# A change to a kernel

A Trainium2 kernel in raw Bass. Each change is traced through the code before it is run; then its result is given, and at the end why.

## The inputs

The reference program's inputs, by name, type and shape:

~~~text
x: float32 [2, 64, 64, 128]
L0_conv_w_qkv: float32 [128, 384]
L0_conv_b_qkv: float32 [384]
L0_conv_rpb: float32 [4, 13, 13]
L0_conv_w_proj: float32 [128, 128]
L0_conv_b_proj: float32 [128]
L1_attn_W: float32 [384, 128]
L1_attn_b: float32 [384]
L1_ffn_W: float32 [128, 128]
L1_ffn_V: float32 [128, 128]
L1_ffn_gamma: float32 [128]
L1_ffn_beta: float32 [128]
~~~

## The kernel

This version passes the check below. Parts that the changes do not touch are left out, as marked.

~~~python
import concourse.bass as bass
from concourse import mybir
from contextlib import ExitStack
def neighborhood_attention_linear_attention_rnn_kernel(
    nc: bass.Bass,
    x: bass.AP,
    w_qkv: bass.AP,
    b_qkv: bass.AP,
    rpb: bass.AP,
    w_proj: bass.AP,
    b_proj: bass.AP,
    attn_w: bass.AP,
# ... lines 13 to 22 left out
):
# ... lines 24 to 32 left out
    SCALE = HD ** -0.5
# ... lines 34 to 36 left out
    NT = B * T // 128
# ... lines 38 to 52 left out
    G = 512
# ... lines 54 to 56 left out
    TG = G // 128
# ... lines 58 to 69 left out
    def wait(e, s, value):
        if not isinstance(value, int) or value > 0:
            e.wait_ge(s, value)
    with ExitStack() as whole:
# ... lines 74 to 77 left out
        def sem(name):
            return whole.enter_context(nc.semaphore(name))
# ... lines 80 to 88 left out
        ln_std = sb("ln_std", [128, NT])
        ln_mean = sb("ln_mean", [128, NT])
        ln_rstd = sb("ln_rstd", [128, NT])
        weights1 = sb("weights1", [128, 5, C])
        weights1_t = sb("weights1_t", [128, 5, C])
        attn_wt, ffn_wt, v_t = weights1_t[:, 0:3, :], weights1_t[:, 3, :], weights1_t[:, 4, :]
        attn_bqk = sb("attn_bqk", [128, 2])
        attn_bv = sb("attn_bv", [128, C])
        tri = sb("tri", [128, 128])
        gamma_c = sb("gamma_c", [128, 1])
        beta_c = sb("beta_c", [128, 1])
        weights1_in = sem("weights1_in")
        weights1_turned = sem("weights1_turned")
        weights1_ready = sem("weights1_ready")
        x_tok = x.rearrange("b h w c -> (b h w) c").rearrange("(t p) c -> p t c", p=128)
        out_tok = out.rearrange("b h w c -> (b h w) c").rearrange("(t p) c -> p t c", p=128)
        t_tok = t_map.rearrange("(t p) c -> p t c", p=128)
        t_chunks = t_map.rearrange("(b p s) c -> p b s c", p=CH, s=L)
        out_chunks = out.rearrange("b h w c -> (b h w) c").rearrange("(b p s) c -> p b s c", p=CH, s=L)
        t_stored = [sem(f"t_stored{b}") for b in range(B)]
        chunked_in = [sem(f"chunked_in{b}") for b in range(B)]
        PARTS = [(slice(0, NT - 3 * TG), slice(NT - 3 * TG, NT))] * 2
        ln_step = [sem(f"ln_step{i}") for i in range(2)]
        ln_root = [sem(f"ln_root{i}") for i in range(2)]
        LN_STEPS = 9
        def layernorm_moments(dve, norm, part):
            step, before, t = ln_step[norm], part * LN_STEPS, PARTS[norm][part]
            me, mo = ln_stats[:, t, 1], ln_stats[:, t, 4]
            se, so = ln_stats[:, t, 2], ln_stats[:, t, 5]
            diff, mean, var = ln_diff[:, t], ln_mean[:, t], ln_var[:, t]
            nc.vector.tensor_tensor(diff, me, mo, ALU.subtract).then_inc(step, 1)
            nc.vector.tensor_tensor(mean, me, mo, ALU.add).then_inc(step, 1)
            nc.vector.tensor_tensor(var, se, so, ALU.add).then_inc(step, 1)
            dve.wait_ge(step, before + 3)
            nc.vector.tensor_tensor(diff, diff, diff, ALU.mult).then_inc(step, 1)
            nc.vector.tensor_scalar(var, var, 1.0 / C, LN_EPS, ALU.mult, ALU.add).then_inc(step, 1)
            nc.vector.tensor_scalar(mean, mean, 0.5, None, ALU.mult).then_inc(step, 1)
# ... lines 126 to 136 stand in the diff
            layernorm_moments(dve, norm, part)
            layernorm_scales(dve, norm, part)
        def layernorm_scalar(act, norm, part):
            t = PARTS[norm][part]
            act.wait_ge(ln_step[norm], part * LN_STEPS + 7)
            nc.scalar.activation(ln_std[:, t], ln_var[:, t], ACT.Sqrt).then_inc(ln_root[norm], 1)
        states = sb("states", [128, L, COLS])
        den = sb("den", [128, TG])
        key_place = sb("key_place", [128, B * HP * WP])
        VT = 4
        value_place = sb("value_place", [128, VT * TG * NH * (HD + 1)])
        with ExitStack() as layer0:
            sb = tensors(layer0)
            q_map = states[:].rearrange("p s c -> p (s c)").rearrange("p (j h c) -> p j h c", j=NB, c=QC)
            k_map = key_place[:].rearrange("p (b h w) -> p b h w", b=B, h=HP)
            bias_tab = sb("bias_tab", [128, 3, 2, NH, KEYS])
            wp = sb("wp", [128, C])
            bp = sb("bp", [128, C])
            VS = 2
            v_rest = sb("v_rest", [NH * REST, VS, NB, VC])
            v_tok = value_place[:].rearrange("p (s t c) -> p s t c", s=VT, t=TG)
            v_stored = [[sem(f"v_stored{b}{i}") for i in range(4)] for b in range(B)]
            v_border_set = sem("v_border_set")
            v_cleared = sem("v_cleared")
            bp_in = sem("bp_in")
            wp_in = sem("wp_in")
            q_now = sb("q_now", [128, 2, NB, Q])
            k_now = sb("k_now", [128, 2, KR, WP])
            q_placed = sem("q_placed")
            k_placed = sem("k_placed")
            x_place = sb("x_place", [128, T])
            PROBS = 4 * NH * KEYS
            probs = x_place[:, 0:PROBS].rearrange("p (n g h k) -> p n g h k", n=2, g=2, h=NH)
            negmax = x_place[:, PROBS:PROBS + 4 * NH].rearrange("p (n g h) -> p n g h", n=2, g=2)
            AFTER = PROBS + 4 * NH
# ... lines 172 to 187 left out
            def score(pe, n, s):
                pe.wait_ge(wp_in, 16)
                wait(pe, biased[1], BIASED * (n + 1))
                pe.wait_ge(k_placed, n + 2)
                pe.wait_ge(q_placed, n + 2)
                for g in range(2):
                    for j in range(GBL):
                        at = g * GBL + j
                        for h in range(NH):
                            hd = slice(h * HD, (h + 1) * HD)
# ... lines 198 to 202 left out
            def bias(n):
                r = n % SB
                rows = 0 if r == 0 else 2 if r == SB - 1 else 1
                for g in range(2):
                    for h in range(NH):
                        nc.vector.tensor_tensor_reduce(
                            out=probs[:, n % 2, g, h, :], in0=ps_s[h][:, g * KEYS:(g + 1) * KEYS],
                            in1=bias_tab[:, rows, g, h, :], scale=-1.0, scalar=3.0e38,
                            op0=ALU.add, op1=ALU.min,
                            accum_out=negmax[:, n % 2, g, h:h + 1]).then_inc(biased[h // 2], BIASED // 4)
            def exponential(act, n, g, heads):
                for h in heads:
                    act.wait_ge(biased[h // 2], n * BIASED + (g * 2 + h % 2 + 1) * (BIASED // 4))
                    last = nc.scalar.activation(probs[:, n % 2, g, h, :], probs[:, n % 2, g, h, :], ACT.Exp,
                                                bias=negmax[:, n % 2, g, h:h + 1], scale=-1.0)
# ... lines 218 to 255 left out
            with ExitStack() as stage:
# ... lines 257 to 311 left out
                def load_sync(sp):
# ... lines 313 to 328 left out
                    sp.sem_inc(v_in[1], BIASED)
# ... lines 330 to 341 left out
                def load_gpsimd(pool):
# ... lines 343 to 348 left out
                    for b in range(B):
                        for edge in (slice(0, PAD), slice(HP - PAD, HP)):
                            nc.gpsimd.memset(k_map[:, b, edge, :], 0.0).then_inc(k_border_set, 1)
                        for edge in (slice(0, PAD), slice(WP - PAD, WP)):
# ... lines 353 to 375 left out
                    for r in range(3):
                        for c in range(2):
                            nc.gpsimd.tensor_tensor(bias_tab[:, r, c, 1:NH],
                                                    bias_tab[:, r, c, 0:1].broadcast_to([128, NH - 1, KEYS]),
                                                    toeplitz[:, 1:NH], ALU.add).then_inc(bias_built, 1)
# ... lines 381 to 387 left out
                    nc.gpsimd.tensor_tensor(bias_tab[:, :, :, 0].rearrange("p r c k -> p (r c) k"),
                                            bias_tab[:, :, :, 0].rearrange("p r c k -> p (r c) k"),
                                            toeplitz[:, 0:1].broadcast_to([128, 6, KEYS]), ALU.add)\
                        .then_inc(bias_built, 1)
                    pool.sem_inc(gathered, 2)
                    for g in range(2):
                        gather(pool, 0, g)
                def load_tensor(pe):
# ... lines 396 to 402 left out
                    def turn_to(g, bank):
                        to = bank[:].rearrange("p (i n) -> p n i", i=TG)
# ... lines 405 to 423 left out
                    def in_order(bank):
                        return bank[:].rearrange("p (n i) -> p i n", i=TG)
# ... lines 426 to 482 left out
                def load_scalar(act):
# ... lines 484 to 490 left out
                    def queries(g):
# ... lines 492 to 495 left out
                        nc.scalar.activation(q_map[:, :, g * GR:(g + 1) * GR, :].rearrange("p j h c -> p h j c"),
                                             pr_q[:].rearrange("p (h j c) -> p h j c", j=NB, c=QC), ACT.Identity,
                                             bias=bqk_n[:, b, 0:1], scale=SCALE).then_inc(q_out, 1)
                    def keys(g):
                        b, r = g // GB, PAD + g % GB * GR
                        act.wait_ge(qk_mm, g * 2 + 2)
                        nc.scalar.activation(k_map[:, b, r:r + GR, PAD:PAD + W],
                                             pr_k[:].rearrange("p (h w) -> p h w", w=W), ACT.Identity,
                                             bias=bqk_n[:, b, 1:2]).then_inc(k_out, 1)
# ... lines 505 to 510 left out
                    def load_weights(g):
# ... lines 512 to 518 left out
                        if g == 2:
                            nc.scalar.dma_start(attn_bqk[:, 0:1], column(attn_b[0:C])).then_inc(weights1_in, 16)
                            nc.scalar.dma_start(attn_bqk[:, 1:2], column(attn_b[C:2 * C])).then_inc(weights1_in, 16)
# ... lines 522 to 528 left out
                    act.sem_inc(exponentiated[0], 1)
                    act.sem_inc(exponentiated[1], 1)
                    nc.scalar.preload_act_table(ACT.Sqrt)
# ... lines 532 to 535 left out
                    for g in range(NG):
                        if g == 6:
                            root(1)
                            nc.scalar.preload_act_table(ACT.Exp)
# ... lines 540 to 548 left out
                def load_vector(dve):
# ... lines 550 to 556 left out
                    def moments_of(b):
                        dve.wait_ge(gn_stats, (b + 1) * GB)
                        at, one = b * GN_STEPS, slice(b, b + 1)
# ... lines 560 to 565 left out
                        nc.vector.tensor_tensor(moments[:, b, 1:2], moments[:, b, 1:2], gsq[:, one], ALU.add)\
                            .then_inc(gn_step, 1)
                    def scales(b):
                        at, one = b * GN_STEPS, slice(b, b + 1)
# ... lines 570 to 574 left out
                        nc.vector.tensor_scalar(gshift[:, one], group[:, b, 1:2], GN_EPS, None, ALU.add)\
# ... lines 576 to 580 left out
                        nc.vector.reciprocal(gscale[:, one], gstd[:, one]).then_inc(gn_step, 1)
# ... lines 582 to 591 left out
                    def biases(b):
                        dve.wait_ge(bias_mm, b + 1)
                        dve.wait_ge(bv_in, 16 * 3)
                        nc.vector.tensor_tensor(bqk_n[:, b, :], ps_g[:, 2:4], bqk[:], ALU.add).then_inc(folded, 1)
                        nc.vector.tensor_tensor(bv_n[:, b, :], ps_g[:, C:2 * C], bv[:], ALU.add).then_inc(folded, 1)
# ... lines 597 to 599 left out
                    def values(g):
# ... lines 601 to 604 left out
                        nc.vector.tensor_tensor(
# ... lines 606 to 608 left out
                            .broadcast_to([128, TG, NH, HD]), ALU.add).then_inc(v_out, 1)
# ... lines 610 to 619 left out
                    for g in range(NG):
# ... lines 621 to 630 left out
                        if g == NG - 5 or g == NG - 3:
# ... lines 632 to 634 left out
                            bias(n)
# ... lines 636 to 662 left out
        with ExitStack() as stage:
# ... lines 664 to 681 left out
            apart = sb("apart", [1, 1], i32)
            one_state = sb("one_state", [128, B])
            one_step = sb("one_step", [128, CH])
            one_out = sb("one_out", [128, C])
            parts = states[:].rearrange("p s c -> p (s c)")
            z = parts[:, 0:2 * G].rearrange("p (s t c) -> p s t c", s=2, t=TG)
            z_t = parts[:, 2 * G:4 * G].rearrange("p (s c) -> p s c", s=2)
            expo, relu, qk_t = [parts[:, i * 4 * G:(i + 1) * 4 * G].rearrange("p (s m c) -> p s m c", s=2, m=2)
                                for i in range(1, 4)]
            VO = TG * (C + 1)
            v_one = value_place[:, 0:2 * VO].rearrange("p (s t c) -> p s t c", s=2, t=TG)
            weights = value_place[:, 2 * VO:2 * VO + 2 * G].rearrange("p (s t c) -> p s t c", s=2, t=TG)
            KV = 2 * (TG + 1) * (C + 1)
            kv = key_place[:, 0:KV].rearrange("p (s t c) -> p s t c", s=2, t=TG + 1)
            k_tok, zn = [key_place[:, KV + i * 2 * G:KV + (i + 1) * 2 * G].rearrange("p (s t c) -> p s t c", s=2, t=TG)
                         for i in range(2)]
            warm, latest = [key_place[:, KV + 4 * G + i * 2 * COLS:KV + 4 * G + (i + 1) * 2 * COLS]
                            .rearrange("p (b i c) -> p b i c", b=B, i=2) for i in range(2)]
            z_shift = ln_diff
            POOL_GROUPS = 4
            ps_z = ps_s[2][:].rearrange("p (t c) -> p t c", c=128)
            ps_q, ps_k = ps_s[3], ps_key[0][:].rearrange("p t c -> p (t c)")
            ps_v = ps_key[1]
            ps_w = ps_o[:].rearrange("p (t c) -> p t c", c=128)
            ps_kv = pr_q[:]
            ps_n, ps_last = ps_s[0], ps_s[1]
            ps_a = [bank[:].rearrange("p (t c) -> p t c", c=128) for bank in (ps_q, ps_k)]
            ps_x = [bank[:].rearrange("p t c -> p (t c)") for bank in (ps_v, ps_z)]
            ps_r = [[ps_w[:, 0, :], ps_kv[:, 0:CH]], [ps_n[:, 0:CH], ps_last[:, 0:CH]]]
            ps_wn, ps_1 = ps_x[0][:, 0:C], ps_x[1]
            ps_begin = ps_w[:, 1, 0:1]
            assert WARM % 2 == 0
            one_set = sem("one_set")
            z_ready = sem("z_ready")
            z_turned = sem("z_turned")
# ... lines 717 to 722 stand in the diff
            k_ready = sem("k_ready")
            v_made = sem("v_made")
            v_ready = sem("v_ready")
            k_turned = sem("k_turned")
            k_out2 = sem("k_out2")
            w_made = sem("w_made")
            w_masked = sem("w_masked")
            kv_made = sem("kv_made")
            kv_zeroed = sem("kv_zeroed")
            kv_step = sem("kv_step")
            n_made = sem("n_made")
            den_ready = sem("den_ready")
            res_ready = sem("res_ready")
            stats_ready = sem("stats_ready")
            KVC = C + 1
            def kv_bank(t):
                return ps_kv[:, t * KVC:(t + 1) * KVC] if t < 3 else ps_last[:, 0:KVC]
            def n_bank(t):
                return ps_n[:, t * KVC:(t + 1) * KVC] if t < 3 else ps_last[:, KVC:2 * KVC]
            def steps(e, ahead, step, between=None):
                ahead()
                step(0, 0)
                step(1, 1)
                for b in range(B):
                    if b and between:
                        between()
                    with e.Fori(b * GB // 2 + (b == 0), (b + 1) * GB // 2 - (b == B - 1)) as r:
                        step(r * 2, 0)
                        step(r * 2 + 1, 1)
                step(NG - 2, 0)
                step(NG - 1, 1)
            def is_first(g):
                return isinstance(g, int) and g == 0
            def is_last(g, n=1):
                return isinstance(g, int) and g >= NG - n
# ... lines 758 to 792 left out
            NE = PARTS[1][0].stop // TG
# ... lines 794 to 796 left out
            def normalise_tiles(e, i, tiles, ready):
                e.wait_ge(ln_step[1], LN_STEPS * (2 if i >= NE else 1))
                if i >= 2:
                    e.wait_ge(zn_turned, i - 1)
                for k in tiles:
                    t = i * TG + k
                    last = e.tensor_scalar(zn[:, i % 2, k, :], res[:, t, :], ln_mean[:, t:t + 1],
                                           ln_rstd[:, t:t + 1], ALU.subtract, ALU.mult)
                last.then_inc(ready, 1)
            with nc.Block() as block:
                @block.gpsimd
                def _(pool):
                    pool.sem_inc(q_ready, 2)
                    load_gpsimd(pool)
                    pool.wait_ge(bp_in, 16)
                    for n in range(STRIPS):
                        if n < 2:
                            pool.wait_ge(k_out, (n + 1) * GB)
                            pool.wait_ge(q_out, (n + 1) * GB)
                        if n + 2 < STRIPS:
                            pool.wait_ge(scored, n + 1)
                            place_keys(n + 2)
                        if n > 0:
                            gather(pool, n, 0)
                        if n + 2 < STRIPS:
                            place_queries(n + 2)
                        if n + 2 == STRIPS:
                            pool.sem_inc(k_placed, 1)
                            pool.sem_inc(q_placed, 1)
                        if n == STRIPS - SB // 2:
                            for i in range(VT):
                                pool.wait_ge(v_stored[B - 1][i], 64 * (GB // VT))
                            nc.gpsimd.memset(v_one, 1.0).then_inc(one_set, 1)
                        if n > 0:
                            gather(pool, n, 1)
                        t = slice(n * ST, (n + 1) * ST)
                        nc.gpsimd.tensor_tensor(res[:, t, :], res[:, t, :],
                                                bp[:].unsqueeze(1).broadcast_to([128, ST, C]), ALU.add)\
                            .then_inc(bias_added, 1)
                    def combine(g, s):
                        pool.wait_ge(qk_read, g * 2 + 3)
                        pool.sem_inc(clip_begun, 1)
                        nc.gpsimd.tensor_scalar(expo[:, s, 0, :], expo[:, s, 0, :], 1.0, None, ALU.min)\
                            .then_inc(clipped, 1)
                        pool.wait_ge(clipped, g)
                        wait(pool, n_made, g)
# ... lines 843 to 849 stand in the diff
                    pool.wait_ge(z_ready, 1)
                    for g in range(1, POOL_GROUPS):
                        if g >= 2:
                            pool.wait_ge(z_turned, g - 1)
                        for t in range(g * TG, (g + 1) * TG):
                            last = nc.gpsimd.tensor_scalar(z[:, g % 2, t % TG, :], res[:, t, :], ln_mean[:, t:t + 1],
                                                           ln_rstd[:, t:t + 1], ALU.subtract, ALU.mult)
                        last.then_inc(z_ready, 1)
                    steps(pool, lambda: None, step)
                    nc.gpsimd.memset(warm[:, :, 0, :], 0.5).then_inc(constants_set, 1)
                    nc.gpsimd.memset(begun[:], 0.0).then_inc(constants_set, 1)
                    for i in range(NG):
                        normalise_tiles(nc.gpsimd, i, p_tiles(i), zn_ready_p)
                @block.tensor
                def _(pe):
                    def turn_rest(n, s):
                        pe.wait_ge(gathered, n + 2)
                        for g in range(2):
                            last = nc.tensor.transpose(ps_turn[0:NH * REST, g, :], probs_rest[:, 1 - s, g, :], ident[:])
                        last.then_inc(turned, 1)
                    def turn_output(n, s):
                        pe.wait_ge(o_out, n + 3)
                        pe.wait_ge(normalised, n + 2)
                        for g in range(2):
                            last = nc.tensor.transpose(ps_turn[:, 2 + g, :], o_n[:, s, g, :], ident[:])
                        last.then_inc(o_turned, 1)
                    def turn_main(n, s):
                        for g in range(2):
                            pe.wait_ge(exponentiated[g], n + 2)
                            for h in range(NH):
                                last = nc.tensor.transpose(ps_key[g][0:MAIN, h, :], probs[:, s, g, h, 0:MAIN],
                                                           ident[:])
                            last.then_inc(turned, 1)
                    def project(n, s, scores=True):
                        pe.wait_ge(o_out, n + 2)
                        if scores:
# ... lines 886 to 892 left out
                    def weigh(n, s):
# ... lines 894 to 898 left out
                        for g in range(2):
                            for j in range(GBL):
                                q = slice(j * Q, (j + 1) * Q)
# ... lines 902 to 904 left out
                            for h in range(NH):
                                for j in range(GBL):
                                    q, hc = slice(j * Q, (j + 1) * Q), slice(h * HC, (h + 1) * HC)
# ... lines 908 to 932 left out
                    pe.sem_inc(n_made, 1)
# ... lines 934 to 938 left out
                    def make_qk(g, s):
                        pe.wait_ge(z_out, g + 1)
                        for m, bank in ((0, ps_q), (1, ps_k)):
                            pe.wait_ge(qk_read, g * 2 + (m + 1))
                            nc.tensor.matmul(bank[:], attn_wt[:, m, :], z_t[:, s, :], start=True, stop=True)\
                                .then_inc(qk_made, 1)
# ... lines 945 to 964 left out
                    def step(g, s):
                        if not is_last(g):
# ... lines 967 to 969 left out
                        pe.wait_ge(q_ready, g + 3)
                        pe.wait_ge(k_ready, g + 3)
                        for i in range(TG):
                            t = slice(i * 128, (i + 1) * 128)
                            last = nc.tensor.matmul(ps_w[:, i, :], qk_t[:, s, 1, t], qk_t[:, s, 0, t],
                                                    start=True, stop=True)
                        last.then_inc(w_made, 1)
                        if is_last(g):
# ... lines 978 to 980 left out
                        for i in range(TG):
                            last = nc.tensor.transpose(ps_z[:, i, :], qk_t[:, s, 1, i * 128:(i + 1) * 128], ident[:])
                        last.then_inc(k_turned, 1)
                        if not is_last(g):
                            make_qk(g + 1, 1 - s)
                        if not is_first(g):
                            outputs(g - 1, 1 - s)
                        pe.wait_ge(v_ready, g + 1)
                        if not is_last(g):
                            make_v(1 - s)
                        pe.wait_ge(k_out2, g + 2)
                        if is_first(g):
                            pe.wait_ge(added, STRIPS)
                        for i in range(TG - is_last(g)):
                            if i == TG - 1 and not is_first(g):
# ... lines 996 to 999 left out
                    def outputs(g, s):
                        pe.wait_ge(w_masked, g + 2)
                        pe.wait_ge(kv_step, g * (TG + 1) + (TG + 1 - is_last(g)))
                        pe.wait_ge(res_ready, g * TG + 1)
                        for i in range(TG):
                            nc.tensor.matmul(n_bank(i), weights[:, s, i, :], v_one[:, s, i, :], start=True, stop=False)
                            last = nc.tensor.matmul(n_bank(i), qk_t[:, s, 0, i * 128:(i + 1) * 128], kv[:, s, i, :],
                                                    start=False, stop=True)
                        last.then_inc(n_made, 1)
# ... lines 1009 to 1022 left out
                    pe.wait_ge(qk_read, 2 * NG + 2)
# ... lines 1024 to 1081 left out
                def _(act):
# ... lines 1083 to 1086 left out
                        act.wait_ge(turned, 3 * m + 3)
                        nc.scalar.activation(rest_t[:, m % 2], ps_turn[0:NH * REST, 0:2, :], ACT.Copy)\
                            .then_inc(rest_out, 1)
                    def strip_out(m):
                        act.wait_ge(o_turned, m + 1)
                        nc.scalar.activation(
                            o_t[:, m % 2, :].rearrange("p (r j c) -> p j r c", r=QR, j=NB),
                            ps_turn[:, 2:4, :].rearrange("p g (j r c) -> p (g j) r c", j=GBL, r=QR), ACT.Copy)\
                            .then_inc(o_out, 1)
                    act.sem_inc(qk_read, 2)
                    act.sem_inc(k_out2, 1)
                    act.sem_inc(o_out, 5)
                    act.sem_inc(rest_out, 2)
                    load_scalar(act)
                    act.wait_ge(v_border_set, 16 * 4 * B)
                    for n in range(STRIPS):
                        if 2 <= n < STRIPS:
                            exponential(act, n, 0, range(NH))
                        if 1 <= n < STRIPS:
                            exponential(act, n, 1, range(NH // 2))
                        if n >= 1:
                            main_out(n - 1)
                        if n >= 1:
                            rest(n - 1)
                        if 1 <= n < STRIPS:
                            exponential(act, n, 1, range(NH // 2, NH))
                        if n >= 3:
                            strip_out(n - 3)
                    def normalise(g, s):
                        for i in range(TG):
                            t = g * TG + i
                            last = nc.scalar.activation(z[:, s, i, :], tile(res, t), ACT.Identity,
                                                        bias=z_shift[:, ds(t, 1)], scale=ln_rstd[:, ds(t, 1)])
                        last.then_inc(z_ready, 1)
                    def copy_z(g, s):
# ... lines 1122 to 1147 stand in the diff
                            copy_z(g + 1, 1 - s)
                        act.wait_ge(k_turned, g + 1)
# ... lines 1150 to 1156 stand in the diff
                        if isinstance(g, int) and g + 2 < POOL_GROUPS:
                            return
                        if not is_last(g, 2):
                            normalise(g + 2, s)
                        elif not is_last(g):
                            nc.scalar.preload_act_table(ACT.Sqrt)
                            layernorm_scalar(act, 1, 0)
                    steps(act, ahead, step, lambda: act.wait_ge(ln_step[0], 2 * LN_STEPS))
                    act.sem_inc(zn_out, 2)
                    def normalise_some(i):
                        act.wait_ge(ln_step[1], LN_STEPS * (2 if i >= NE else 1))
                        for k in a_tiles(i):
                            t = i * TG + k
                            last = nc.scalar.activation(zn[:, i % 2, k, :], res[:, t, :], ACT.Identity,
                                                        bias=ln_diff[:, t:t + 1], scale=ln_rstd[:, t:t + 1])
                        last.then_inc(zn_ready_a, 1)
                    normalise_some(0)
                    normalise_some(1)
                    for i in range(NG):
                        if i == AHEAD:
                            layernorm_scalar(act, 1, 1)
                        act.wait_ge(zn_turned, i + 1)
                        nc.scalar.activation(zn_t[:, :, i * CG:(i + 1) * CG],
                                             ps_a[i % 2][:].rearrange("p t (c s) -> p s (t c)", s=L), ACT.Copy)\
                            .then_inc(zn_out, 1)
                        if i + 2 < NG:
                            normalise_some(i + 2)
                    act.wait_ge(bn_step, 2)
                    nc.scalar.activation(bstd[:], bvar[:], ACT.Sqrt).then_inc(bn_root, 1)
                    nc.scalar.preload_act_table(ACT.Sigmoid)
                    act.wait_ge(bn_step, 8)
                    for b in range(B):
                        act.sem_inc(warmed[b], 1)
                    for k in range(WARM):
                        for b in range(B):
# ... lines 1192 to 1194 left out
                            nc.scalar.activation(to, ps_r[b][k % 2][:], ACT.Sigmoid, bias=shift, scale=scale)\
                                .then_inc(warmed[b], 1)
                    for s in range(L):
                        for b in range(B):
                            act.wait_ge(step_made[b], s + 1)
                            nc.scalar.activation(latest[:, b, s % 2, :], ps_r[b][s % 2][:], ACT.Sigmoid,
                                                 bias=bshift[:]).then_inc(step_done[b], 1)
                @block.sync
                def _(sp):
# ... lines 1204 to 1222 left out
                    first = 0
                    for s in ENDS:
                        sp.wait_ge(y_added, 2 + s + 1)
                        sp.dma_start(out_chunks[:, :, first:s + 1, :], y_out[:, :, first:s + 1, :])\
                            .then_inc(y_stored, 16)
                        first = s + 1
                @block.vector
                def _(dve):
# ... lines 1231 to 1233 left out
                    def normalise(m):
                        dve.wait_ge(weighed, m + 1)
                        for g in range(2):
                            nc.vector.reciprocal(
# ... lines 1238 to 1246 left out
                    def residual(m):
                        dve.wait_ge(bias_added, m + 1)
                        dve.wait_ge(projected, IDLE + m + 1)
                        for i in range(ST):
                            last = nc.vector.tensor_tensor(res[:, m * ST + i, :], out_p(i), res[:, m * ST + i, :],
                                                           ALU.add)
                        last.then_inc(added, 1)
                    def measure(m):
                        dve.wait_ge(added, m + 1)
                        for t in range(m * ST, (m + 1) * ST):
                            nc.vector.bn_stats(ln_stats[:, t, :], res[:, t, :]).then_inc(measured, 1)
                    dve.sem_inc(w_masked, 1)
                    dve.sem_inc(res_ready, 1)
                    dve.sem_inc(k_ready, 2)
                    dve.sem_inc(main_out_v, 2)
                    dve.sem_inc(normalised, 3)
                    load_vector(dve)
                    dve.wait_ge(v_border_set, 16 * 4 * B)
                    dve.wait_ge(k_out, NG)
                    dve.wait_ge(qk_mm, 2 * NG)
                    dve.wait_ge(v_mm, NG)
                    nc.vector.memset(o_t[:], 0.0).then_inc(o_cleared, 1)
                    for n in range(STRIPS + 4):
                        if 2 <= n <= STRIPS:
                            dve.wait_ge(scored, n + 1)
                        if n >= 5:
                            residual(n - 5)
                        if 2 <= n < STRIPS:
                            bias(n)
                        if 1 <= n <= STRIPS:
                            main_out(n - 1)
                        if 2 <= n <= STRIPS + 1:
                            normalise(n - 2)
                        if n >= 5:
                            measure(n - 5)
                        if n == STRIPS - 1:
# ... lines 1283 to 1295 stand in the diff
                    def combine(g, s):
                        dve.wait_ge(qk_read, g * 2 + 4)
# ... lines 1298 to 1303 stand in the diff
                                                attn_bv[:].unsqueeze(1).broadcast_to([128, TG, C]), ALU.add)\
                            .then_inc(v_ready, 1)
                    def outputs(g):
                        dve.wait_ge(n_made, g + 2)
                        nc.vector.tensor_scalar(den[:, 0:3], ps_n[:, 0:3 * KVC]
                                                .rearrange("p (t c) -> p t c", c=KVC)[:, :, C],
                                                DEN_EPS, None, ALU.add).then_inc(den_ready, 1)
                        nc.vector.tensor_scalar(den[:, 3:4], ps_last[:, 2 * KVC - 1:2 * KVC], DEN_EPS, None, ALU.add)\
                            .then_inc(den_ready, 1)
                        dve.wait_ge(den_ready, g * 3 + 2)
                        nc.vector.reciprocal(den[:], den[:]).then_inc(den_ready, 1)
                        dve.wait_ge(den_ready, g * 3 + 3)
                        for i in reversed(range(TG)):
                            t = g * TG + i
                            nc.vector.scalar_tensor_tensor(out=tile(res, t), in0=n_bank(i)[:, 0:C],
                                                           scalar=den[:, i:i + 1], in1=tile(res, t),
                                                           op0=ALU.mult, op1=ALU.add).then_inc(res_ready, 1)
                    def statistics(g):
                        dve.wait_ge(res_ready, g * TG + (TG + 1))
                        for i in range(TG):
                            t = g * TG + i
                            nc.vector.bn_stats(tile(ln_stats, t), tile(res, t)).then_inc(stats_ready, 1)
                    def mask(g, s):
                        dve.wait_ge(w_made, g + 1)
                        nc.vector.tensor_tensor(weights[:, s], ps_w[:],
                                                tri[:].unsqueeze(1).broadcast_to([128, TG, 128]), ALU.mult)\
                            .then_inc(w_masked, 1)
                    def step(g, s):
                        if is_last(g):
                            last_step(g, s)
                            return
                        mask(g, s)
                        if is_first(g):
                            dve.wait_ge(measured, NT)
                            layernorm_moments(dve, 0, 1)
                        if is_last(g, 2):
# ... lines 1340 to 1345 stand in the diff
                        if not is_last(g, 2):
                            values(g + 1, 1 - s)
# ... lines 1348 to 1354 stand in the diff
                        dve.wait_ge(kv_made, g + 1)
                        nc.vector.tensor_copy(kv[:, s, 0, :], kv[:, 1 - s, TG, :]).then_inc(kv_step, 1)
                        for i in range(n):
                            dve.wait_ge(kv_step, g * (TG + 1) + (i + 1))
                            nc.vector.tensor_tensor(kv[:, s, i + 1, :], kv_bank(i), kv[:, s, i, :], ALU.add)\
                                .then_inc(kv_step, 1)
                        dve.wait_ge(kv_step, g * (TG + 1) + (n + 1))
                    def last_step(g, s):
                        layernorm_scales(dve, 1, 0)
                        values(g, s)
                        mask(g, s)
                        outputs(g - 1)
                        sums(g, s)
                        statistics(g - 2)
                        statistics(g - 1)
                    def new_batch():
# ... lines 1371 to 1380 stand in the diff
                        measure(STRIPS - 1)
                        dve.wait_ge(kv_zeroed, 1)
                    dve.sem_inc(wx_read, 2)
                    dve.sem_inc(zn_ready_v, AHEAD)
                    def product_statistics(g, s):
                        dve.wait_ge(wx_made, g + 1)
                        nc.vector.bn_stats(tile(bstats, g), ps_x[s][:]).then_inc(wx_read, 1)
                    steps(dve, ahead, step, new_batch)
                    outputs(NG - 1)
                    product_statistics(0, 0)
                    product_statistics(1, 1)
                    statistics(NG - 1)
                    product_statistics(2, 0)
                    dve.wait_ge(stats_ready, NT)
                    layernorm_moments(dve, 1, 1)
                    normalise_tiles(nc.vector, AHEAD, V_TILES, zn_ready_v)
                    product_statistics(3, 1)
                    layernorm_scales(dve, 1, 1)
                    for g in range(4, NG):
                        if AHEAD < g + 3 < NG:
                            normalise_tiles(nc.vector, g + 3, V_TILES, zn_ready_v)
                        product_statistics(g, g % 2)
                    dve.wait_ge(wx_read, NG + 2)
                    nc.vector.bn_aggr(bmv[:], bstats[:].rearrange("p g s -> p (g s)")).then_inc(bn_step, 1)
                    dve.wait_ge(bn_step, 1)
                    nc.vector.tensor_scalar(bvar[:], bmv[:, 1:2], BN_EPS, None, ALU.add).then_inc(bn_step, 1)
                    dve.wait_ge(bn_root, 1)
                    nc.vector.reciprocal(bscale[:], bstd[:]).then_inc(bn_step, 1)
                    dve.wait_ge(bn_step, 3)
                    nc.vector.scalar_tensor_tensor(out=bshift[:], in0=bmv[:, 0:1], scalar=bscale[:],
                                                   in1=gamma_c[:], op0=ALU.mult, op1=ALU.mult).then_inc(bn_step, 1)
                    nc.vector.tensor_tensor(first_scale[:], bscale[:], gamma_c[:], ALU.mult).then_inc(bn_step, 1)
                    nc.vector.tensor_scalar(w_scaled[:], weights1[:, 3, :], bscale[:], gamma_c[:],
                                            ALU.mult, ALU.mult)\
                        .then_inc(bn_step, 1)
                    dve.wait_ge(bn_step, 4)
# ... lines 1417 to 1419 left out
                    nc.vector.tensor_tensor(first_shift[:], ps_begin, bshift[:], ALU.add).then_inc(bn_step, 1)
                    dve.wait_ge(wn_turned, 1)
                    nc.vector.tensor_copy(wn_t[:], ps_wn).then_inc(wn_ready, 1)
                    dve.sem_inc(y_added, 2)
                    for b in range(B):
                        dve.wait_ge(chunked_in[b], 16)
                    for s in range(L):
                        dve.wait_ge(y_turned, B * (s + 1))
                        nc.vector.tensor_tensor(y_out[:, :, s, :], ps_a[s % 2][:, 0:B, :], chunked[:, :, s, :], ALU.add)\
# ... lines 1429 to 1440 left out
            with nc.Block() as block:
# ... lines 1442 to 1465 left out
                def _(act):
                    flag = act.alloc_register("act_apart")
                    act.reg_load(flag, apart[0:1, 0:1])
                    with act.If_ne(flag, 0):
                        act.wait_ge(single_start, 1)
                        act.sem_inc(single_done, 1)
                        with act.Fori(0, CH) as c:
                            with act.Fori(0, L) as i:
# ... lines 1474 to 1476 left out
                                nc.scalar.activation(cols, ps_1[:, 0:B], ACT.Sigmoid, bias=bshift[:])
                                nc.scalar.activation(one_state[:], ps_1[:, 0:B], ACT.Sigmoid, bias=bshift[:])\
# ... lines 1479 to 1496 left out
def _window_mask():
# ... lines 1498 to 1500 left out
    def inside(first, n, keys):
        at = first + np.arange(n)
        start = np.clip(at - k // 2, 0, size - k)
        key = first - k // 2 + np.arange(keys)
# ... lines 1505 to 1537 left out
~~~

## The check

Each version is built for the chip and then run in the instruction-level simulator with its race detector on. The run must end, and the outputs must be finite and agree with the reference within bounds. A version can fail by a data race, a semaphore race, a deadlock, NaN or inf, wrong values, a read of memory that it has not written, or a refusal by the build. The simulator fills memory that was never written with NaN and refuses most reads of bytes that still belong to an earlier tile. The race detector takes semaphore waits and drains, with what follows from them, as order. Queue order serves between TensorE's matmuls and transposes, except in the row-tile case below; on another engine it does not order a compute instruction's write after an earlier compute instruction's read, whatever the distance. It also counts as data races, when nothing orders them, two engines on one PSUM bank and 32-partition quadrant, reads included; two matmuls from different row tiles of one tiling mode into one bank and quadrant; and two Pool instructions in which different Q7 cores both read or both write the same 16 partitions, the cores being counted from each operand's start partition. A wait on an engine's compute instruction covers its earlier compute instructions. Most reads of SBUF or PSUM bytes last written under another tensor's name are refused, padding included.

## Change 1, to the kernel above

~~~diff
--- before.py
+++ after.py
@@ -126,11 +126,13 @@
             dve.wait_ge(step, before + 6)
             nc.vector.scalar_tensor_tensor(out=var, in0=diff, scalar=0.25, in1=var,
                                            op0=ALU.mult, op1=ALU.add).then_inc(step, 1)
-        def layernorm_scales(dve, norm, part):
+        def layernorm_scales(dve, norm, part, first=0):
             step, before, t = ln_step[norm], part * LN_STEPS, PARTS[norm][part]
+            t = slice(t.start + first, t.stop)
             dve.wait_ge(ln_root[norm], part + 1)
             nc.vector.reciprocal(ln_rstd[:, t], ln_std[:, t]).then_inc(step, 1)
             dve.wait_ge(step, before + 8)
+            t = PARTS[norm][part]
             nc.vector.scalar_tensor_tensor(out=ln_diff[:, t], in0=ln_mean[:, t], scalar=-1.0, in1=ln_rstd[:, t],
                                            op0=ALU.mult, op1=ALU.mult).then_inc(step, 1)
         def layernorm_vector(dve, norm, part):
@@ -717,6 +719,9 @@
             z_out = sem("z_out")
             clipped = sem("clipped")
             clip_begun = sem("clip_begun")
+            first_exp = sem("first_exp")
+            first_clip = sem("first_clip")
+            first_scaled = sem("first_scaled")
             qk_made = sem("qk_made")
             qk_read = sem("qk_read")
             q_ready = sem("q_ready")
@@ -843,7 +848,9 @@
                         nc.gpsimd.tensor_tensor(qk_t[:, s, 0, :], expo[:, s, 0, :], relu[:, s, 0, :], ALU.add)\
                             .then_inc(q_ready, 1)
                     def step(g, s):
-                        if not is_last(g):
+                        if is_first(g):
+                            pool.sem_inc(clipped, 1)
+                        elif not is_last(g):
                             combine(g + 1, 1 - s)
                     pool.wait_ge(q_placed, STRIPS + 1)
                     pool.wait_ge(ln_step[0], LN_STEPS)
@@ -1122,26 +1129,35 @@
                         act.wait_ge(z_turned, g + 1)
                         nc.scalar.activation(z_t[:, s, :], ps_z[:].rearrange("p t c -> p (t c)"), ACT.Copy)\
                             .then_inc(z_out, 1)
+                    def exponential_of(g, s, m):
+                        act.wait_ge(qk_made, g * 2 + (m + 1))
+                        act.wait_ge((q_ready, k_ready)[m], g + 1)
+                        return nc.scalar.activation(expo[:, s, m, :], (ps_q, ps_k)[m][:], ACT.Exp,
+                                                    bias=attn_bqk[:, m:m + 1])
+                    def clip(g, s, m):
+                        nc.scalar.activation(relu[:, s, m, :], (ps_q, ps_k)[m][:], ACT.Relu,
+                                             bias=attn_bqk[:, m:m + 1]).then_inc(qk_read, 1)
                     def exponentials(g, s):
-                        for m, bank, free in ((0, ps_q, q_ready), (1, ps_k, k_ready)):
-                            act.wait_ge(qk_made, g * 2 + (m + 1))
-                            act.wait_ge(free, g + 1)
-                            nc.scalar.activation(expo[:, s, m, :], bank[:], ACT.Exp, bias=attn_bqk[:, m:m + 1])
-                            nc.scalar.activation(relu[:, s, m, :], bank[:], ACT.Relu, bias=attn_bqk[:, m:m + 1])\
-                                .then_inc(qk_read, 1)
+                        for m in range(2):
+                            exponential_of(g, s, m)
+                            clip(g, s, m)
                     def ahead():
                         nc.scalar.preload_act_table(ACT.Sqrt)
                         layernorm_scalar(act, 0, 0)
                         main_out(STRIPS - 1)
                         rest(STRIPS - 1)
                         strip_out(STRIPS - 3)
+                        nc.scalar.preload_act_table(ACT.Exp)
                         strip_out(STRIPS - 2)
                         act.wait_ge(q_placed, STRIPS + 1)
                         act.wait_ge(k_placed, STRIPS + 1)
                         copy_z(0, 0)
-                        nc.scalar.preload_act_table(ACT.Exp)
                         strip_out(STRIPS - 1)
-                        exponentials(0, 0)
+                        exponential_of(0, 0, 0).then_inc(first_exp, 1)
+                        exponential_of(0, 0, 1)
+                        act.wait_ge(first_clip, 1)
+                        act.sem_inc(qk_read, 1)
+                        clip(0, 0, 1)
                         act.wait_ge(ln_step[0], LN_STEPS)
                     def step(g, s):
                         if not is_last(g):
@@ -1150,7 +1166,7 @@
                         nc.scalar.activation(k_tok[:, s], ps_z[:], ACT.Copy).then_inc(k_out2, 1)
                         if not is_last(g):
                             exponentials(g + 1, 1 - s)
-                        if is_first(g):
+                        if isinstance(g, int) and g == 1:
                             nc.scalar.preload_act_table(ACT.Sqrt)
                             layernorm_scalar(act, 0, 1)
                             nc.scalar.preload_act_table(ACT.Exp)
@@ -1283,13 +1299,15 @@
                             dve.wait_ge(measured, PARTS[0][0].stop)
                             layernorm_moments(dve, 0, 0)
                         if n == STRIPS:
-                            layernorm_scales(dve, 0, 0)
-                            dve.wait_ge(ln_step[0], LN_STEPS)
+                            dve.wait_ge(ln_root[0], 1)
+                            nc.vector.reciprocal(ln_rstd[:, 0:TG], ln_std[:, 0:TG]).then_inc(first_scaled, 1)
+                            dve.wait_ge(first_scaled, 1)
                             dve.wait_ge(q_placed, STRIPS + 1)
                             for t in range(TG):
                                 last = nc.vector.tensor_scalar(z[:, 0, t, :], res[:, t, :], ln_mean[:, t:t + 1],
                                                                ln_rstd[:, t:t + 1], ALU.subtract, ALU.mult)
                             last.then_inc(z_ready, 1)
+                            layernorm_scales(dve, 0, 0, TG)
                             dve.wait_ge(one_set, 1)
                             dve.wait_ge(k_placed, STRIPS + 1)
                             nc.vector.memset(kv[:, 1, TG, :], 0.0).then_inc(kv_zeroed, 1)
@@ -1298,6 +1316,13 @@
                         nc.vector.scalar_tensor_tensor(out=qk_t[:, s, 1, :], in0=expo[:, s, 1, :], scalar=1.0,
                                                        in1=relu[:, s, 1, :], op0=ALU.min, op1=ALU.add)\
                             .then_inc(k_ready, 1)
+                    def combine_queries(g, s):
+                        if g > 0:
+                            dve.wait_ge(qk_read, g * 2 + 3)
+                            dve.wait_ge(n_made, g)
+                        nc.vector.scalar_tensor_tensor(out=qk_t[:, s, 0, :], in0=expo[:, s, 0, :], scalar=1.0,
+                                                       in1=relu[:, s, 0, :], op0=ALU.min, op1=ALU.add)\
+                            .then_inc(q_ready, 1)
                     def values(g, s):
                         dve.wait_ge(v_made, g + 1)
                         nc.vector.tensor_tensor(v_one[:, s, :, 0:C], ps_v[:],
@@ -1340,6 +1365,8 @@
                             dve.wait_ge(z_ready, NG)
                             dve.wait_ge(stats_ready, PARTS[1][0].stop)
                             layernorm_moments(dve, 1, 0)
+                        if is_first(g):
+                            combine_queries(1, 1)
                         combine(g + 1, 1 - s)
                         if not is_first(g):
                             outputs(g - 1)
@@ -1348,7 +1375,7 @@
                             if not is_first(g):
                                 statistics(g - 1)
                         sums(g, s)
-                        if is_first(g):
+                        if isinstance(g, int) and g == 1:
                             layernorm_scales(dve, 0, 1)
                     def sums(g, s):
                         n = TG - is_last(g)
@@ -1371,10 +1398,11 @@
                         nc.vector.memset(kv[:, 1, TG, :], 0.0).then_inc(kv_zeroed, 1)
                         dve.wait_ge(kv_zeroed, 2)
                     def ahead():
-                        dve.wait_ge(qk_read, 3)
-                        nc.vector.scalar_tensor_tensor(out=qk_t[:, 0, 0, :], in0=expo[:, 0, 0, :], scalar=1.0,
-                                                       in1=relu[:, 0, 0, :], op0=ALU.min, op1=ALU.add)\
-                            .then_inc(q_ready, 1)
+                        dve.wait_ge(first_exp, 1)
+                        nc.vector.tensor_scalar(relu[:, 0, 0, :], ps_q[:], attn_bqk[:, 0:1], 0.0,
+                                                ALU.add, ALU.max).then_inc(first_clip, 1)
+                        dve.wait_ge(first_clip, 1)
+                        combine_queries(0, 0)
                         combine(0, 0)
                         residual(STRIPS - 1)
                         values(0, 0)
~~~

### Trace

1. Hunks in order.
 - `layernorm_scales` gains `first`; the reciprocal covers `t.start + first` onward, `ln_diff` the whole part.
 - Semaphores `first_exp`, `first_clip`, `first_scaled` are new.
 - Pool `step(0)` replaces `combine(1, 1)` with `pool.sem_inc(clipped, 1)`.
 - ACT: `exponentials` is split; `ahead` moves the Exp preload and hands the first query relu to DVE.
 - ACT and DVE: norm 0, part 1 moves from g == 0 to g == 1.
 - DVE: the first TG reciprocals come early; `combine_queries` is added, used for groups 0 and 1; `ahead` computes relu from `ps_q`.

2. Does the split reciprocal leave a gap? DVE waits `ln_root[0] >= 1`, writes `ln_rstd[:, 0:TG]`, and waits `first_scaled >= 1`. The z reads of `ln_mean` need moment increment 6; the root was issued after 7, so they are covered. The later call writes columns TG onward, waits `ln_step[0] >= 8`, and computes `ln_diff` over all of part 0. Columns 0 to TG-1 were already waited for. Increments remain 7 + 2 = 9. Pool and ACT still wait for 9 before using the other columns. No byte is missing.

3. First group, ACT side. `exponential_of(0, 0, 0)` waits `qk_made >= 1` and `q_ready >= 1`, reads `ps_q`, writes `expo[:, 0, 0, :]`, and raises `first_exp` on completion. DVE waits for it, then reads the same bank. ACT next reads `ps_k`, which is `ps_key[0]`, while `ps_q` is `ps_s[3]`: different tensors. Two engines therefore never read the query bank together.

4. Can PE overwrite `ps_q` early? `make_qk(1)` waits `qk_read >= 3` for m = 0. The semaphore starts at 2; the third is `act.sem_inc(qk_read, 1)`, a sequencer increment. The Trainium skill's PSUM page warns that such an increment does not mark earlier engine work as complete. Here it follows `act.wait_ge(first_clip, 1)`, and `first_clip` is raised by the DVE relu, issued only after `first_exp`. Both readers are therefore complete. `clip(0, 0, 1)` makes 4 and protects `ps_k`.

5. New operands. `tensor_scalar(relu..., ps_q[:], attn_bqk[:, 0:1], 0.0, ALU.add, ALU.max)` has one PSUM tensor input, an SBUF `[128, 1]` scalar and an immediate; the output is in SBUF. VectorE may read PSUM. `attn_bqk` is written by DMA; ACT reads it in the exponential before `first_exp`, so whatever orders ACT after that DMA also orders DVE. `relu` lies in `states`, formerly `q_map`; DVE waited `q_placed >= STRIPS + 1` beforehand. The relu is waited for through `first_clip` before `combine_queries(0, 0)`, and `expo` through `first_exp`.

6. Group 1 queries. `combine_queries(1, 1)` waits `qk_read >= 5` and `n_made >= 1`. The fifth is `clip(1, 1, 0)`, behind its exponential on ACT. `n_made` has PE's initial 1, and `qk_t[:, 1, 0]` has no earlier PE reader. PE reaches `make_qk(1)` in step 0 before it waits `v_ready`, so DVE blocking here closes no cycle; the following `combine(1, 1)` waits for 6 anyway.

7. Could `q_ready`, raised by two engines, race? Pool gives 2, DVE gives 3 and 4, and Pool `combine(2, 0)` gives 5. DVE's third follows ACT's exponential, which waited for Pool's initial increment. Pool's fifth waits `n_made >= 2`, raised by PE `outputs(0, 0)` in step 1, behind `q_ready >= 4`. The fifth cannot come before the fourth. ACT's exponential for g = 3 waits 4, so `expo[:, 1, 0]` is not overwritten before DVE reads it. For g = 2 the wait for 3 covers DVE's read of slot 0, and Pool's in-place clip follows ACT through `qk_read >= 7`.

8. Pool counts. `clipped` is 1 after step 0. `combine(2)` makes it 2 and waits for 2; `combine(3)` makes 3 and waits for 3; the last, NG-1, makes NG-1. These match. `clip_begun` loses one increment: its total falls from NG-1 to NG-2. No printed line waits for it; the DVE and ACT step bodies contain no such wait. Parts of PE's steps are left out, so a wait there cannot be ruled out or assumed.

9. Norm 0, part 1 in the new place. DVE step 0 still issues the moments: 9 + 7 = 16. ACT step 1, after `exponentials(2, 0)`, waits for 16, writes `ln_std`, and raises `ln_root[0]` to 2. DVE at the end of step 1 waits for 2 and brings `ln_step[0]` to 18. ACT's exponentials there need `k_ready >= 3`, raised in DVE `ahead`, and PE's `make_qk(2)`, whose waits do not concern DVE's scales. No cycle.

10. Does ACT read part 1 too early? Part 1 is the last three groups. `normalise(g + 2)` first reaches it at g = NG-5. If NG were 8 with two batches of 4, this would be g = 3, before the `between` wait for 18. ACT step 3 first waits `k_turned >= 4`; PE's step 3 waited `k_ready >= 6`. Initial 2 plus combines of groups 0 to 3 give 6, the last issued in DVE step 2, after the scales at the end of step 1. A wait on it covers the earlier DVE instructions. Larger groupings meet the batch wait or have later steps in between.

11. Activation tables. `layernorm_scalar(act, 0, 0)` precedes the moved Exp preload. The following strip and z activations are Copy, which the Trainium skill's ScalarE page lists as a filler function in every set. Step 1 loads Sqrt and restores Exp before the next exponentials. This also closes.

12. Forecast: the riskiest new access is DVE's read of `ps_q`, shared in time with ACT and PE; `first_exp`, and the `first_clip` wait before `act.sem_inc(qk_read, 1)`, close it. What remains is the missing `clip_begun` increment, with no printed waiter; a counted PE wait would hang. On the printed lines the version should pass.

Verdict before the run: it passes the check (chance of passing: 77 in 100).

### Result

The version passed the check. It also gave the right result on a Trainium2 chip.

## Why change 1 passed

A near version failed with a semaphore race:

~~~text
SemaphoreRace: DVE (I-5028) waits for semaphore $198 qk_read >= 3, which can be met by Activation (I-3044) (incremented it to 3) and also by DVE (I-5026) (incremented it to 4): on hardware the wait may pass after either.
~~~

From that version to this one:

~~~diff
--- before.py
+++ after.py
@@ -721,4 +721,5 @@
             clip_begun = sem("clip_begun")
             first_exp = sem("first_exp")
+            first_clip = sem("first_clip")
             first_scaled = sem("first_scaled")
             qk_made = sem("qk_made")
@@ -1155,4 +1156,6 @@
                         exponential_of(0, 0, 0).then_inc(first_exp, 1)
                         exponential_of(0, 0, 1)
+                        act.wait_ge(first_clip, 1)
+                        act.sem_inc(qk_read, 1)
                         clip(0, 0, 1)
                         act.wait_ge(ln_step[0], LN_STEPS)
@@ -1315,6 +1318,7 @@
                             .then_inc(k_ready, 1)
                     def combine_queries(g, s):
-                        dve.wait_ge(qk_read, g * 2 + 3)
-                        wait(dve, n_made, g)
+                        if g > 0:
+                            dve.wait_ge(qk_read, g * 2 + 3)
+                            dve.wait_ge(n_made, g)
                         nc.vector.scalar_tensor_tensor(out=qk_t[:, s, 0, :], in0=expo[:, s, 0, :], scalar=1.0,
                                                        in1=relu[:, s, 0, :], op0=ALU.min, op1=ALU.add)\
@@ -1397,6 +1401,6 @@
                         dve.wait_ge(first_exp, 1)
                         nc.vector.tensor_scalar(relu[:, 0, 0, :], ps_q[:], attn_bqk[:, 0:1], 0.0,
-                                                ALU.add, ALU.max).then_inc(qk_read, 1)
-                        dve.wait_ge(qk_read, 3)
+                                                ALU.add, ALU.max).then_inc(first_clip, 1)
+                        dve.wait_ge(first_clip, 1)
                         combine_queries(0, 0)
                         combine(0, 0)
~~~

The easiest place to break was `qk_read`, which PE waits on before refilling `ps_q` and ACT also raises. The first query relu moved to DVE, and its completion must still count towards `make_qk(1)`'s wait for 3.

In the near version that relu raised `qk_read` itself, while ACT's `clip(0, 0, 1)` raised it too. After the initial 2, nothing ordered the two increments. The message names this: DVE I-5028 waits for 3, which Activation I-3044 (to 3) or DVE I-5026 (to 4) can meet. Likely I-5026 is the relu and I-3044 is `clip(0, 0, 1)`. If ACT came first, the wait could pass before the relu had finished.

Here the relu raises `first_clip`, and DVE waits on that before `combine_queries(0, 0)`. ACT does `act.wait_ge(first_clip, 1)`, then `act.sem_inc(qk_read, 1)`, then `clip(0, 0, 1)`. All printed increments of `qk_read` now come from ACT: 3 means the relu is done, 4 that the key clip is done. The Trainium skill's PSUM page says a sequencer increment does not show that earlier engine work completed; the wait on `first_clip`, raised by the relu itself, supplies that. The rule that one wait must not be met by different unordered increments comes from the check and the message.

The trace in hindsight. The forecast was right. Step 4 decided it: the third `qk_read` increment stands behind `act.wait_ge(first_clip, 1)`, so 3 covers the exponential and the relu. It never asked whether two engines could each meet that wait, which is the near version's fault; step 7 put that question only to `q_ready`. Recounted, its order there holds: 2 from Pool, 3 and 4 from DVE, 5 from Pool behind `n_made >= 2`.



Step 5 rested on the unprinted wait for the `attn_bqk` DMA, and step 8 left a possible waiter on `clip_begun` open. The pass settles that the total of NG-2 strands no waiter, and that step 9's move makes no cycle.

To carry over. When one of two reads of a PSUM bank moves to another engine, check that, for each wait on the semaphore freeing the bank, every increment that the wait does not count is ordered after the wait or after the increments it counts, and that, where the count that stands for the new reader is made by another engine, that engine has first waited for the new reader's completion.
